# A change to a kernel

A Trainium2 kernel in raw Bass. Each change is traced through the code before it is run; then its result is given, and at the end why.

## The inputs

The reference program's inputs, by name, type and shape:

~~~text
x: float32 [8, 1024, 128]
adj: int32 [8, 1024, 1024]
L0_gnn_W: float32 [128, 128]
L0_gnn_a: float32 [256, 1]
L0_ffn_gamma: float32 [128]
L0_ffn_beta: float32 [128]
L0_ffn_Wr: float32 [128, 8]
L0_ffn_br: float32 [8]
L0_ffn_W1: float32 [8, 128, 256]
L0_ffn_b1: float32 [8, 256]
L0_ffn_W2: float32 [8, 256, 128]
L0_ffn_b2: float32 [8, 128]
L1_gnn_a0: float32 [128]
L1_gnn_a1: float32 [128]
L1_gnn_a2: float32 [128]
L1_gnn_a3: float32 [128]
L1_ffn_Wr: float32 [128, 8]
L1_ffn_br: float32 [8]
L1_ffn_W1: float32 [8, 128, 128]
L1_ffn_b1: float32 [8, 128]
L1_ffn_g1: float32 [8, 128]
L1_ffn_be1: float32 [8, 128]
L1_ffn_m1: float32 [8, 128]
L1_ffn_v1: float32 [8, 128]
L1_ffn_W2: float32 [8, 128, 128]
L1_ffn_b2: float32 [8, 128]
L1_ffn_g2: float32 [8, 128]
L1_ffn_be2: float32 [8, 128]
L1_ffn_m2: float32 [8, 128]
L1_ffn_v2: float32 [8, 128]
L1_ffn_Wo: float32 [8, 128, 128]
L1_ffn_bo: float32 [8, 128]
~~~

## The kernel

This version passes the check below. Parts that the changes do not touch are left out, as marked.

~~~python
from contextlib import ExitStack
from itertools import accumulate
import concourse.bass as bass
from concourse import mybir
F32 = mybir.dt.float32
BF16 = mybir.dt.bfloat16
I32 = mybir.dt.int32
ALU = mybir.AluOpType
ACT = mybir.ActivationFunctionType
AX_X = mybir.AxisListType.X
P = 128
HALF = 512
# ... lines 13 to 35 left out
def program(nc, x, adj, p, out):
    B, N, D = x.shape
    NT = N // P
    E = p["L0_ffn_W1"].shape[0]
# ... lines 40 to 42 left out
    with ExitStack() as whole:
        sems = []
        def sem(name):
            sems.append(name)
            return whole.enter_context(nc.semaphore(name))
        def sb(name, shape, dt=F32, ctx=whole):
            return ctx.enter_context(nc.sbuf_tensor(name, shape, dt))
# ... lines 50 to 59 left out
        WIDE = P + 2 + E
        Wg = sb("Wg", [P, WIDE])
# ... lines 62 to 102 left out
        for n, k in names:
# ... lines 104 to 106 left out
            elif k == 1:
                src = src.rearrange("(o h) -> o h", o=1)
            loads.append((prow[at[n]:at[n] + k, :], src))
        with ExitStack() as ctx:
# ... lines 111 to 148 left out
            def _(dve):
                dve.wait_ge(gat_loaded, 96)
                nc.vector.tensor_scalar(Wg[:, P + 2:WIDE], Wr0[:, :], gb[:, 0:1], None, ALU.mult).then_inc(gat_loaded, 1)
# ... lines 152 to 202 left out
        with ExitStack() as ctx:
# ... lines 204 to 215 left out
            H = tile("H", [P, 2, NT, WIDE])
# ... lines 217 to 226 left out
            m1, m2, k1, dd, ex, s1 = (tile(n, [P, NT]) for n in ("m1", "m2", "k1", "dd", "ex", "s1"))
            CH = tile("CH", [P, NT + 1, E], BF16)
            NEXT = tile("NEXT", [P, E])
            AT = tile("AT", [P, 2, NT])
            before = tile("before", [P, P], BF16)
            mine, upto = tile("mine", [P, E]), tile("upto", [P, E])
            ip, ik = tile("ip", [P, 1], I32), tile("ik", [P, NB], I32)
            rowno, kth, hot = tile("rowno", [P, 1]), tile("kth", [P, NB]), tile("hot", [P, NB])
            pf, ef, used, got, rel = (tile(n, [P, 1]) for n in ("pf", "ef", "used", "got", "rel"))
            ubf, below = tile("ubf", [P, 1], BF16), tile("below", [P, E], BF16)
            taken, rest = tile("taken", [P, 1]), tile("rest", [P, 1])
            within, upto_k = tile("within", [P, 2]), tile("upto_k", [1, 2])
            stored_by, until, UNTIL = tile("stored_by", [1, 2, NB + 1]), tile("until", [1, 2, 2]), tile("UNTIL", [1, 4], I32)
            pick8, full = tile("pick8", [P, E]), tile("full", [P, 1])
            jrow, dest = tile("jrow", [P, 1]), tile("dest", [P, 1])
            tail, koff, kspare = tile("tail", [1, E], I32), tile("koff", [1, NB]), tile("kspare", [1, NB])
            var, half, diff, prod = (tile(n, [P, 2 * E]) for n in ("bn_var", "bn_half", "bn_diff", "bn_prod"))
            lcol, lone = tile("lcol", [P, 1]), tile("lone", [1, 1])
            T = [ctx.enter_context(nc.psum_tensor(f"T{i}", [P, N], F32)) for i in range(2)]
            O = ctx.enter_context(nc.psum_tensor("O", [P, N], F32))
            M = [ctx.enter_context(nc.psum_tensor(f"M{i}", [P, HALF], F32)) for i in range(2)]
            F1T = M[1][:, :].bitcast(BF16)
            mv_ready, inv_ready, dstep, xg_ready, kept, looked, spread_ready, xr_ready = (sem("a_" + n) for n in (
                "mv_ready", "inv_ready", "dve_step", "xg_ready", "kept", "looked", "spread_ready", "xr_ready"))
            xnt_ps, xnt_ready, elt_ps, x_added = ([sem(f"a_{n}{h}") for h in range(2)] for n in (
                "xnt_ps", "xnt_ready", "elt_ps", "x_added"))
            h_ps, h_ready = ([sem(f"a_{n}{k}") for k in range(3)] for n in ("h_ps", "h_ready"))
            root_ready, g_ps, g_ready, f2_ready, f1t_ps, f1r_ready, nm_ready, t_ready, r4_ready, y_ready, pr_ready = (
                sem("a_" + n) for n in ("root_ready", "g_ps", "g_ready", "f2_ready", "f1t_ps", "f1r_ready", "nm_ready", "t_ready", "r4_ready",
                                        "y_ready", "pr_ready"))
            hs_ready, pv_done, ex_ready, el_ready = (sem("a_" + n) for n in ("hs_ready", "pv_done", "ex_ready", "el_ready"))
            (lg_ps, lg_read, dd_ready, share_ready, ch_ready, rk_ps, rk_read, at_ready, cstep, masks, table_step,
             tail_ready, tails, zero_ready, before_ready) = (sem("b_" + n) for n in (
                 "lg_ps", "lg_read", "dd_ready", "share_ready", "ch_ready", "rk_ps", "rk_read", "at_ready", "const_step",
                 "masks", "table_step", "tail_ready", "tails", "zero_ready",
                 "before_ready"))
# ... lines 263 to 268 stand in the diff
            def part(name):
                return NMW[:, ends[name] - sizes[name]:ends[name]]
            XB = part("XB").rearrange("p (k t d) -> p k t d", k=3, t=4)
            XT, W1E, W2E, B1E, RS0 = (part(n).rearrange("p (k n) -> p k n", k=2) for n in ("XT", "W1E", "W2E", "B1E", "RS"))
            ST0, MV0 = (part(n).rearrange("p (t n) -> p t n", t=NT) for n in ("ST", "MV"))
            assert ends["RS"] <= HELD and RING * BLOCK == HELD and HC * BLOCK == N
            YB = NMW[:, HELD:2 * HELD].rearrange("p (k t d) -> p k t d", k=RING, t=4)
            GE = R4[:, :, :].rearrange("p q (c n) -> p q c n", c=HC)
            bN, bU, bY = ([t[:, h * HALF:(h + 1) * HALF] for h in range(2)] for t in (T[0], T[1], O))
            XP = [m[:, :] for m in M]
            turned, xt_ready, w1_ready, w2_ready, u_ready, ge_ready, out_ready, yb_ready = (sem("bb_" + n) for n in (
                "turned", "xt_ready", "w1_ready", "w2_ready", "u_ready", "g_ready", "y_ready", "yb_ready"))
            xb_loaded = [sem(f"bb_xb_loaded{q}") for q in range(3)]
            x0_step, x0_done = sem("bb_x0_step"), sem("bb_x0_done")
            X0_MEANS, X0_ROOT, X0_NORM, X0_TURNED, X0_READ = 1, 3, 5, 7, 9
            JOIN, NORM, TURN, LATE, ROWS_STEP = 27, 33, 35, 17, 2 * E + 1
            OTHERS, ROWS_FROM = RING + 1, RING + 1
            assert HC == 2 and NB == 39 and NT == 8 and ROWS_FROM + E < 18 and EARLY + 16 - 4 <= 24 < JOIN and RING + E // 2 == EARLY == RING + 4
            block = ctx.enter_context(nc.Block())
            THIRD = [(0, 3), (3, 6), (6, 8)]
            MH = [M[0], M[1], M[0]]
            def rows(b, t):
                return X[:, (b * NT + t) * P:(b * NT + t + 1) * P]
            @block.sync
            def _(sp):
                def load(b):
                    for t in range(NT):
                        sp.wait_ge(nm_ready, (b - 1) * NT + t + 1)
                        sp.wait_ge(looked, (b - 1) * NT // 2 + t // 2 + 1)
                        sp.dma_start(ADJ[:, t, :], adj[b, t * P:(t + 1) * P, :]).then_inc(adj_loaded[t], 16)
                def load_x(b, loaded):
                    sp.dma_start(X[:, b * N:(b + 1) * N].rearrange("p (t d) -> p t d", t=NT),
                                 x[b].rearrange("(t p) d -> p t d", p=P)).then_inc(loaded, 16)
                def keep(b):
                    sp.wait_ge(nm_ready, (b + 1) * NT)
                    if b >= 1:
# ... lines 305 to 354 left out
                def late(n):
# ... lines 356 to 362 left out
                    elif w == 3:
                        sp.dma_start(mask0[:, e * HALF:(e + 2) * HALF], kept_masks[0, :, e * HALF:(e + 2) * HALF]
                                     ).then_inc(late_loaded, 16)
                sp.wait_ge(t_ready, LAST * NT)
                sp.wait_ge(table_step, TAKEN)
                for k in range(NB):
# ... lines 369 to 375 left out
                    elif EARLY <= k < EARLY + 4:
                        for j in (2 * k - EARLY - RING, 2 * k - EARLY - RING + 1):
                            store(j)
                    elif k >= EARLY + 4:
# ... lines 380 to 385 left out
            def _(pool):
# ... lines 387 to 396 left out
                def keep_logits(b):
                    for k in range(3):
                        pool.wait_ge(h_ready[k], b + 1)
                    if b >= 3:
                        pool.wait_ge(lg_read, b - 2)
                    g_.tensor_copy(XG[:, b % 3, :, :], H[:, b % 2, :, P + 2:WIDE]).then_inc(xg_ready, 1)
                def root_r(b):
                    pool.wait_ge(spread_ready, b + 1)
                    g_.tensor_tensor(ROOT_R[:, b % 2, :], SPREAD_R[:, b % 2, :], half8, ALU.pow).then_inc(root_ready, 1)
                def norm_r(b):
                    pool.wait_ge(root_ready, b + 1)
                    if b >= 2:
                        pool.wait_ge(sent[b % 2], b // 2 * EACH)
                    for t in range(NT):
                        i = g_.tensor_scalar(XR[b % 2][:, t * P:(t + 1) * P], rows(b, t), LESS_R[:, b % 2, t:t + 1],
                                            ROOT_R[:, b % 2, t:t + 1], ALU.add, ALU.mult)
                    i.then_inc(xr_ready, 1)
                def send(b, kts):
                    for kt in kts:
                        if kt == 0:
                            pool.wait_ge(xr_ready, b + 1)
                            pool.wait_ge(at_ready, b + 1)
                        t = kt % NT
                        g_.indirect_dma_start(sorted_x, bass.IndirectOffsetOnAxis(ap=AT_I[b % 2][:, kt:kt + 1], axis=0),
                                             XR[b % 2][:, t * P:(t + 1) * P], None).then_inc(sent[b % 2], 16)
                g_.memset(EL[:, 0:P], 1.0 / P).then_inc(g_ready, 1)
                root(0)
                g_.memset(zero[:, :], 0.0).then_inc(zero_ready, 1)
                g_.memset(half[:, :], -0.5).then_inc(half_ready, 1)
                g_.affine_select(out=before[:, :], in_=ones[:, :], compare_op=ALU.is_gt, fill=0.0, base=0,
                                pattern=[[1, P]], channel_multiplier=-1).then_inc(before_ready, 1)
                op(g_.iota, ip[:, :], [[0, 1]], base=0, channel_multiplier=1)
                op(g_.iota, ik[:, :], [[1, NB]], base=0, channel_multiplier=0)
                g_.tensor_copy(pf[:, :], ip[:, :]).then_inc(masks, 1)
                g_.tensor_copy(kth[:, :], ik[:, :]).then_inc(masks, 1)
                keep_logits(0)
# ... lines 433 to 440 stand in the diff
                    elif sending >= 0:
                        pool.wait_ge(t_ready, g + 1)
                        k = (c - 1) % NT
                        send(sending, (2 * k, 2 * k + 1))
                    if c == 2 and b + 2 < B:
                        root(b + 2)
                    if c == 4 and b < LAST:
                        keep_logits(b + 1)
                    if c == 5 and b >= 1:
                        root_r(b - 1)
                        norm_r(b - 1)
                    if c == 7 and b == 1:
                        pool.wait_ge(half_ready, 1)
                        pool.wait_ge(var_ready, 2)
                        g_.tensor_tensor(var[:, :], var[:, :], half[:, :], ALU.pow).then_inc(half_ready, 1)
                def send_pair(b, k):
                    send(b, (2 * k, 2 * k + 1))
                def gather(b, t):
                    for k in range(2):
                        col = b * 2 * NT + k * NT + t
                        g_.indirect_dma_start((y0, y1)[b][:, k * NT + t, :], None, sorted_y,
                                             bass.IndirectOffsetOnAxis(ap=ROW_I[:, col:col + 1], axis=0)).then_inc(early, 16)
                send_pair(LAST - 1, 0)
                send_pair(LAST - 1, 1)
                root_r(LAST)
                norm_r(LAST)
                for k in range(2, NT):
                    send_pair(LAST - 1, k)
                for k in range(NT):
                    send_pair(LAST, k)
                pool.wait_ge(table_step, UNTIL_READY)
                for q in range(2):
                    stored = pool.value_load(UNTIL[0:1, q:q + 1], min_val=16 * EARLY // 2, max_val=16 * ((NB + 1 - q) // 2))
                    hold(pool, yb_stored[q], stored)
                pool.wait_ge(x0_step, ROWS_STEP)
                for t in range(NT):
                    pool.wait_ge(turned, 18 + t)
                    gather(0, t)
                pool.wait_ge(x0_done, X0_MEANS)
                g_.tensor_tensor(RS0[:, 0, :], MV0[:, :, 1], eps8, ALU.add).then_inc(x0_done, 1)
                pool.wait_ge(x0_done, X0_MEANS + 1)
                g_.tensor_tensor(RS0[:, 1, :], RS0[:, 0, :], half8, ALU.pow).then_inc(x0_done, 1)
                for q in range(2):
                    stored = pool.value_load(UNTIL[0:1, 2 + q:3 + q], min_val=16 * EARLY // 2, max_val=16 * ((NB + 1 - q) // 2))
                    hold(pool, yb_stored[q], stored)
                pool.wait_ge(early, 16 * 2 * NT)
                for t in range(NT):
                    if 34 + t <= NB:
                        pool.wait_ge(turned, 34 + t)
                    gather(1, t)
            @block.tensor
            def _(pe):
                def turn_x(b, h):
                    if b < 3:
                        pe.wait_ge((x_first, x_second, x_third)[b], 16)
                    elif b == 3:
                        pe.wait_ge(x_rest, 16 * (B - 3))
# ... lines 498 to 504 stand in the diff
                        if b == 3:
                            pe.wait_ge(pcol_step, 2)
                    for t in range(4 * h, 4 * h + 4):
                        i = pe.transpose(M[h][:, t % 4 * P:(t % 4 + 1) * P], rows(b, t), ident[:, :])
                    i.then_inc(xnt_ps[h], 1)
                def project(b, k):
                    pe.wait_ge(xnt_ready[k > 0], b + 1)
                    if k == 0:
                        pe.wait_ge(xnt_ready[1], b + 1)
                    elif k == 2:
                        pe.wait_ge(h_ready[0], b + 1)
                    first, end = THIRD[k]
                    for t in range(first, end):
                        i = pe.matmul(MH[k][:, (t - first) * WIDE:(t - first + 1) * WIDE], XNT[:, t * P:(t + 1) * P], Wg[:, :],
                                      start=True, stop=True)
                    i.then_inc(h_ps[k], 1)
                def turn_f1(b):
                    pe.wait_ge(f2_ready, b + 1)
                    if b >= 2:
                        pe.wait_ge(x_added[1], b - 1)
                    for t in range(NT):
                        i = pe.transpose(F1T[0:3, t * P:(t + 1) * P], F3[:, t, :], identb[:, :])
                    i.then_inc(f1t_ps, 1)
                def turn_el(b, h):
                    pe.wait_ge(el_ready, 2 * b + h + 1)
                    if h == 0 and b + 2 < B:
                        pe.wait_ge(h_ready[2], b + 3)
                    elif h == 0:
# ... lines 533 to 538 stand in the diff
                        i = pe.transpose(M[h][:, t % 4 * P:(t % 4 + 1) * P], EL[:, t * P:(t + 1) * P], ident[:, :])
                    i.then_inc(elt_ps[h], 1)
                def route(b, tiles):
                    pe.wait_ge(x_added[0], b + 1)
                    for t in tiles:
                        i = pe.matmul(M[0][:, t * E:(t + 1) * E], EL[:, t * P:(t + 1) * P], Wg[:, P + 2:WIDE], start=True, stop=True)
# ... lines 545 to 552 stand in the diff
                        i = pe.matmul(RK[:, (t + 1) * E:(NT + 1) * E].rearrange("p (l e) -> p l e", e=E), ones[:, :],
                                      CH[:, t:t + 1, :].to_broadcast([P, later, E]), start=False, stop=(t == NT - 1))
                    i.then_inc(rk_ps, 1)
                def logits(g):
                    b, c = g // NT, g % NT
                    if c == 0:
                        pe.wait_ge(f1r_ready, b + 1)
                    if g >= 2:
                        pe.wait_ge(y_ready, g - 1)
                    t = T[g % 2]
                    for h in range(2):
                        for r in range(4 * h, 4 * h + 4):
                            if c == 0:
                                pe.wait_ge(nm_ready, b * NT + r + 1)
                            pe.matmul(t[:, r * P:(r + 1) * P], NM[:, b % 2, r, c * P:(c + 1) * P],
                                      identb[:, :], start=(r % 4 == 0), stop=False)
                        i = pe.matmul(t[:, h * HALF:(h + 1) * HALF], ones[:, :], F1R[:, b % 2, h * HALF:(h + 1) * HALF],
                                      start=False, stop=True)
                    i.then_inc(t_ready, 1)
                def attend(g, halves=(0, 1)):
                    b, c = g // NT, g % NT
                    pe.wait_ge(hs_ready, g + 1)
                    for h in halves:
                        if c == 0:
                            if b >= 1:
                                pe.wait_ge(el_ready, 2 * b - 1 + h)
                            pe.matmul(O[:, h * HALF:(h + 1) * HALF], ones[:, :], one_row[:, :], start=True, stop=False)
                        pe.matmul(O[:, h * HALF:(h + 1) * HALF], HS[:, g % 3, :], Y[:, g % 4, h * HALF:(h + 1) * HALF],
                                  start=False, stop=(c == NT - 1)).then_inc(pv_done, 1)
                pe.wait_ge(g_ready, 2)
                pe.matmul(T[0][:, 0:WIDE], EL[:, 0:P], Wg[:, :], start=True, stop=True)
                pe.matmul(T[0][:, WIDE:WIDE + E], EL[:, P:2 * P], Wr0[:, :], start=True, stop=True).then_inc(g_ps, 1)
                for h in range(2):
                    turn_x(0, h)
                pe.wait_ge(g_ready, 3)
                for k in range(3):
                    project(0, k)
                turn_f1(0)
                for g in range(G):
                    b, c = g // NT, g % NT
                    logits(g)
                    if c == 1 and b < LAST:
                        for h in range(2):
                            turn_x(b + 1, h)
                    if c == 2 and b < LAST:
                        for k in range(2):
# ... lines 599 to 604 stand in the diff
                    if c == 5 and b >= 1:
                        route(b - 1, range(0, 4))
                    if c == 6 and b < LAST:
                        turn_f1(b + 1)
                    if c == 7 and b == 1:
                        pe.wait_ge(f1r_ready, 3)
                        pe.wait_ge(par_loaded, 16 * len(loads))
# ... lines 612 to 619 stand in the diff
                        pe.matmul(M[1][:, 0:1], before[:, :], ubf[:, :], start=True, stop=True).then_inc(table_step, 1)
                    if b == LAST and c == 2:
                        pe.wait_ge(table_step, 3)
                        pe.matmul(M[0][0:1, 0:EARLY], rel[:, :], hot[:, 0:EARLY], start=True, stop=True)
                        pe.matmul(M[0][0:1, EARLY:2 * EARLY], ef[:, :], hot[:, 0:EARLY], start=True, stop=True
                                  ).then_inc(table_step, 1)
                    if c == 5 and b >= 1:
                        route(b - 1, range(4, NT))
                TB, TC, PL = M[0][:, 0:1 + E], M[1][:, 0:5 * NB + 2], M[1][:, HALF // 2:HALF // 2 + P]
                def turn(k):
                    pe.wait_ge(xb_loaded[k % 3], 16 * (k // 3 + 1))
                    if k < 2:
                        pe.wait_ge(y_ready, G - 1)
                    for t in range(4):
                        j = pe.transpose(bN[k % 2][:, t * P:(t + 1) * P], XB[:, k % 3, t, :], ident[:, :])
                    j.then_inc(turned, 1)
                def result(k):
                    q = k % 2
                    pe.wait_ge(ge_ready, 2 * k + 2)
                    pe.wait_ge(w2_ready, k + 1)
                    if k >= 2:
                        pe.wait_ge(yb_ready, k - 1)
                    else:
                        pe.wait_ge(el_ready, 2 * B)
                    for c in range(HC):
                        for t in range(4):
                            j = pe.matmul(bY[q][:, t * P:(t + 1) * P], GE[:, q, c, t * P:(t + 1) * P], W2E[:, q, c * P:(c + 1) * P],
                                          start=(c == 0 and t == 0), stop=(c == HC - 1 and t == 3))
                    j.then_inc(out_ready, 1)
                def work(k):
                    q = k % 2
                    pe.wait_ge(xt_ready, k + 1)
                    pe.wait_ge(w1_ready, k + 1)
                    if k == 0:
                        pe.wait_ge(y_ready, G)
# ... lines 655 to 685 left out
                rank(LAST - 1)
                for k in range(NB):
# ... lines 688 to 698 left out
                    if k == 3:
                        rank(LAST)
# ... lines 701 to 708 left out
            def _(act):
                def copy_xnt(b, h):
# ... lines 711 to 713 left out
                    nc.scalar.copy(XNT[:, h * HALF:(h + 1) * HALF], M[h][:, :]).then_inc(xnt_ready[h], 1)
                def copy_h(b, k):
# ... lines 716 to 720 left out
                    nc.scalar.copy(H[:, b % 2, first:end, :].rearrange("p t d -> p (t d)"), MH[k][:, 0:(end - first) * WIDE]
                                   ).then_inc(h_ready[k], 1)
                def relu(g):
                    b, c = g // NT, g % NT
                    act.wait_ge(t_ready, g + 1)
# ... lines 726 to 844 left out
            def _(dve):
# ... lines 846 to 852 left out
                def convert(b, t):
                    dve.wait_ge(adj_loaded[t], 16 * (b + 1))
                    if t == 0 and b >= 2:
                        dve.wait_ge(t_ready, (b - 1) * NT)
# ... lines 857 to 881 left out
                def parts(b):
                    for k in range(3):
                        dve.wait_ge(h_ready[k], b + 1)
# ... lines 885 to 897 left out
                def copy_f1(b):
                    dve.wait_ge(f1t_ps, b + 1)
                    if b >= 2:
                        dve.wait_ge(t_ready, (b - 1) * NT)
# ... lines 902 to 916 left out
                def elu(b):
                    for h in range(2):
                        dve.wait_ge(ex_ready, 2 * b + h + 1)
                        el = EL[:, h * HALF:(h + 1) * HALF]
                        v.scalar_tensor_tensor(out=el, in0=el, scalar=1.0, in1=O[:, h * HALF:(h + 1) * HALF], op0=ALU.min,
                                               op1=ALU.max).then_inc(el_ready, 1)
                def add(b):
                    for h in range(2):
                        dve.wait_ge(elt_ps[h], b + 1)
                        xb = X[:, b * N + h * HALF:b * N + (h + 1) * HALF]
                        v.scalar_tensor_tensor(out=xb, in0=M[h][:, :], scalar=-1.0, in1=xb, op0=ALU.add,
                                               op1=ALU.add).then_inc(x_added[h], 1)
                def first_max(logits, top, onehot, number):
                    op(v.tensor_reduce, top[:, :], logits, AX_X, ALU.max)
                    op(v.tensor_tensor, Q[:, :, :], logits, wide(top[:, :]), ALU.is_equal)
                    op(v.tensor_tensor, Q[:, :, :], Q[:, :, :], order[:, :].unsqueeze(1).to_broadcast([P, NT, E]), ALU.mult)
                    op(v.tensor_reduce, k1[:, :], Q[:, :, :], AX_X, ALU.max)
                    v.tensor_copy(number, k1[:, :])
                    op(v.tensor_tensor, onehot, Q[:, :, :], wide(k1[:, :]), ALU.is_equal)
                def choose_first(b):
                    dve.wait_ge(lg_ps, b + 1)
                    dve.wait_ge(xg_ready, b + 1)
                    v.tensor_tensor(LG[:, :, :], M[0][:, 0:NT * E].rearrange("p (t e) -> p t e", e=E), XG[:, b % 3, :, :], ALU.add
                                    ).then_inc(lg_read, 1)
                    dve.wait_ge(lg_read, b + 1)
                    dve.wait_ge(root_ready, b + 1)
                    op(v.tensor_tensor, LG[:, :, :], LG[:, :, :], wide(ROOT_R[:, b % 2, :]), ALU.mult)
                    op(v.tensor_tensor, LG[:, :, :], LG[:, :, :], br0[:, :].unsqueeze(1).to_broadcast([P, NT, E]), ALU.add)
                    first_max(LG[:, :, :], m1, OH1[:, :, :], CHOSEN[:, b * 2 * NT:b * 2 * NT + NT])
                def choose_second(b):
                    op(v.scalar_tensor_tensor, out=L2[:, :, :], in0=OH1[:, :, :], scalar=-1e30, in1=LG[:, :, :],
                       op0=ALU.mult, op1=ALU.add)
                    first_max(L2[:, :, :], m2, OH2[:, :, :], CHOSEN[:, b * 2 * NT + NT:(b + 1) * 2 * NT])
                    v.tensor_tensor(CH[:, 0:NT, :], OH1[:, :, :], OH2[:, :, :], ALU.add).then_inc(ch_ready, 1)
                    v.tensor_tensor(dd[:, :], m2[:, :], m1[:, :], ALU.subtract).then_inc(dd_ready, 1)
# ... lines 952 to 958 stand in the diff
                    dve.wait_ge(rk_read, b + 1)
                    for k, oh in enumerate((OH1, OH2)):
                        op(v.tensor_tensor, Q[:, :, :], SEAT[:, :, :], oh[:, :, :], ALU.mult)
                        op(v.tensor_reduce, AT[:, k, :], Q[:, :, :], AX_X, ALU.add)
                    v.tensor_copy(ROW[:, b * 2 * NT:(b + 1) * 2 * NT], AT[:, :, :].rearrange("p k t -> p (k t)"))
                    if b >= 2:
                        dve.wait_ge(sent[q], b // 2 * EACH)
                    v.tensor_copy(AT_I[q][:, :], AT[:, :, :].rearrange("p k t -> p (k t)")).then_inc(at_ready, 1)
                def shares(b):
                    dve.wait_ge(dd_ready, 2 * b + 2)
                    op(v.tensor_scalar, s1[:, :], ex[:, :], 1.0, None, ALU.add)
                    op(v.reciprocal, s1[:, :], s1[:, :])
                    v.tensor_copy(SHARE[:, b * 2 * NT:b * 2 * NT + NT], s1[:, :])
                    v.tensor_tensor(SHARE[:, b * 2 * NT + NT:(b + 1) * 2 * NT], ex[:, :], s1[:, :], ALU.mult
                                    ).then_inc(share_ready, 1)
                def block_rows():
                    dve.wait_ge(masks, 2)
                    op(v.tensor_reduce, mine[:, :], ident[:, :].rearrange("p (j e) -> p e j", e=E), AX_X, ALU.add)
                    op(v.tensor_tensor, pick8[:, :], mine[:, :], order[:, :], ALU.mult)
                    op(v.tensor_reduce, got[:, :], pick8[:, :], AX_X, ALU.add)
                    op(v.tensor_scalar, upto[:, :], order[:, :], got[:, :], None, ALU.is_lt)
                    op(v.tensor_scalar, ef[:, :], got[:, :], -1.0, float(E), ALU.mult, ALU.add)
                    op(v.tensor_tensor, jrow[:, :], pf[:, :], ef[:, :], ALU.subtract)
                    op(v.tensor_scalar, jrow[:, :], jrow[:, :], float(BLOCK // E), None, ALU.mult)
                    op(v.scalar_tensor_tensor, out=rowno[:, :], in0=ef[:, :], scalar=float(SEATS), in1=jrow[:, :],
                       op0=ALU.mult, op1=ALU.add)
                    for b in range(2):
                        v.tensor_scalar(within[:, b:b + 1], jrow[:, :], (b + 1.0) * N, None, ALU.is_lt)
                    op(v.tensor_scalar, rel[:, :], rowno[:, :], -float(SPARE), None, ALU.add)
                    op(v.tensor_scalar, koff[:, :], kth[0:1, :], float(BLOCK), None, ALU.mult)
                def full_blocks():
                    op(v.tensor_tensor, pick8[:, :], mine[:, :], NEXT[:, :], ALU.mult)
                    op(v.tensor_reduce, got[:, :], pick8[:, :], AX_X, ALU.add)
                    op(v.tensor_scalar, got[:, :], got[:, :], -float(BLOCK), None, ALU.add)
                    op(v.tensor_tensor, full[:, :], got[:, :], rowno[:, :], ALU.is_ge)
                    v.tensor_copy(ubf[:, :], full[:, :]).then_inc(table_step, 1)
                def take_full():
                    dve.wait_ge(table_step, 2)
                    op(v.tensor_copy, got[:, :], M[1][:, 0:1])
                    v.tensor_scalar(hot[:, 0:EARLY], kth[:, 0:EARLY], got[:, :], full[:, :], ALU.is_equal, ALU.mult
                                    ).then_inc(table_step, 1)
                def list_full():
                    dve.wait_ge(table_step, TAKEN - 1)
                    v.tensor_reduce(taken[:, :], hot[:, 0:EARLY], AX_X, ALU.add)
                    v.tensor_scalar(FROM[:, 0:EARLY], M[0][0:1, 0:EARLY], float(SPARE), None, ALU.add)
                    v.tensor_copy(EXPERT[:, 0:EARLY], M[0][0:1, EARLY:2 * EARLY]).then_inc(table_step, 1)
                TB, TC, PL = M[0][:, 0:1 + E], M[1][:, 0:5 * NB + 2], M[1][:, HALF // 2:HALF // 2 + P]
# ... lines 1006 to 1046 left out
                def variances():
                    dve.wait_ge(pcol_step, 1)
                    v.tensor_copy(pcol[:, :], M[1][:, 0:R]).then_inc(pcol_step, 1)
                    dve.wait_ge(pcol_step, 2)
                    for k in range(2):
                        v.tensor_scalar(var[:, k * E:(k + 1) * E], col(f"v{k + 1}"), BN_EPS, None, ALU.add).then_inc(var_ready, 1)
                def batch_norms():
                    dve.wait_ge(half_ready, 2)
                    for k in range(2):
                        u, w = diff[:, k * E:(k + 1) * E], prod[:, k * E:(k + 1) * E]
                        s, t = bn[:, 2 * k * E:(2 * k + 1) * E], bn[:, (2 * k + 1) * E:(2 * k + 2) * E]
                        op(v.tensor_tensor, u, col(f"b{k + 1}"), col(f"m{k + 1}"), ALU.subtract)
                        op(v.tensor_tensor, s, col(f"g{k + 1}"), var[:, k * E:(k + 1) * E], ALU.mult)
                        op(v.tensor_tensor, w, u, s, ALU.mult)
                        v.tensor_tensor(t, w, col(f"be{k + 1}"), ALU.add)
                dve.wait_ge(g_ready, 1)
                v.tensor_scalar(EL[:, P:2 * P], EL[:, 0:P], gb[:, 1:2], float(P), ALU.mult, ALU.mult).then_inc(g_ready, 1)
                dve.wait_ge(g_ps, 1)
                v.tensor_tensor(Wg[:, :], Wg[:, :], T[0][:, 0:WIDE], ALU.subtract)
                v.tensor_tensor(br0[:, :], br0[:, :], T[0][:, WIDE:WIDE + E], ALU.add).then_inc(g_ready, 1)
                dve.wait_ge(x_first, 16)
                stats(0)
                op(v.memset, F1R[:, :, :], 0.0)
                v.memset(one_row[:, :], 1.0 / P)
                for e in range(E):
                    v.memset(NEXT[:, e:e + 1], float(e * SEATS))
                v.memset(CH[:, :, :], 0.0)
                v.memset(stored_by[:, :, :], 0.0)
                for t in range(NT - 3):
                    convert(0, t)
                parts(0)
                convert(0, NT - 3)
                copy_f1(0)
                for t in range(NT - 2, NT):
                    convert(0, t)
                for g in range(G):
                    b, c = g // NT, g % NT
                    if c == 3 and b >= 1:
                        elu(b - 1)
# ... lines 1086 to 1092 stand in the diff
                    if c == 0 and b == 0:
                        dve.wait_ge(x_second, 16)
                        stats(1)
                    if c == STATS and b + 2 < B:
                        if b == 0:
                            dve.wait_ge(x_third, 16)
                        elif b == 1:
                            dve.wait_ge(x_rest, 16 * (B - 3))
                        stats(b + 2)
                    if b == LAST and c == 1:
                        take_full()
                    if b == LAST and c == 2:
                        list_full()
                    if c == 3 and b == 0:
                        block_rows()
                    if c == 2 and b >= 2:
                        shares(b - 2)
                    if c == 4 and b >= 1:
                        add(b - 1)
                    if c == 4 and b < LAST:
                        parts(b + 1)
                    if c == 5 and b >= 1:
                        stats_r(b - 1)
                    if c == 6 and b < LAST:
                        copy_f1(b + 1)
                    if b < LAST:
                        for t in (((), (), (), (0, 1), (2, 3), (4, 5), (6,), (7,)) if b == 0 else ((0,), (), (1, 2, 3), (4, 5), (), (6,), (7,), ()))[c]:
                            convert(b + 1, t)
                    if c == 6 and b >= 1:
                        choose_first(b - 1)
                    if c == 7 and 1 <= b < LAST:
                        choose_second(b - 1)
                    if c == 7 and b == 1:
                        variances()
                    if c == 7 and b == 2:
# ... lines 1128 to 1247 left out
        def edge_attention(kinds, ctx, pre):
# ... lines 1249 to 1266 left out
            M = ctx.enter_context(nc.psum_tensor(pre + "M", [P, HALF], F32))
            (mv_ready, rs_ready, xn_ready, dstep, pstep, xt_ps, xt_ready, made, t_ready, t_read, acc_ready, r4_ready, y_ready,
             shift_ready, pr_ready, pv_done, x_added, xb_ready, next_mv_ready, next_rs_ready, next_xn_ready, nt_ps, nt_ready,
             ft_ready, row_ready, joined) = (either(n) for n in (
                 "mv_ready", "rs_ready", "xn_ready", "dve_step", "pool_step", "xt_ps", "xt_ready", "made", "t_ready",
# ... lines 1272 to 1334 left out
            def _(pe):
                def turn_x(b, h, second=False):
# ... lines 1337 to 1339 left out
                    elif reached(b, 2):
                        hold(pe, nt_ready, 2 * b - 2)
                    for t in range(4):
                        i = pe.transpose(M[:, t * P:(t + 1) * P], XN[:, bass.ts(4 * h + t, P)], ident[:, :])
                    i.then_inc(xt_ps, 1)
                def turn_next(b, h, turned):
# ... lines 1346 to 1350 left out
                    for t in range(4):
                        i = pe.transpose(M[:, t * P:(t + 1) * P], XNN[:, bass.ts(4 * h + t, P)], ident[:, :])
                    i.then_inc(nt_ps, 1)
                def scores(b, r):
                    g = b * NT + r
                    hold(pe, made, g + 1)
                    for k in range(K):
# ... lines 1358 to 1365 left out
                        i.then_inc(t_ready, 1)
# ... lines 1367 to 1384 left out
                def batch(b, first, last):
                    for r in range(NT):
# ... lines 1387 to 1391 left out
                        elif not first:
# ... lines 1393 to 1395 left out
                        elif not first:
# ... lines 1397 to 1411 left out
            def _(act):
                def copy_xt(b, h):
                    act.wait_ge(xt_ps, 2 * b + h + 1)
                    wait(act, t_ready, (b - 1) * NT * K)
                    wait(act, made, (b - 1) * NT)
                    nc.scalar.copy(XT[:, bass.ds((b % 2) * N + h * HALF, HALF)], M[:, :]).then_inc(xt_ready, 1)
                def copy_next(b, h):
                    act.wait_ge(nt_ps, 2 * b + h + 1)
                    nc.scalar.copy(XTN[:, bass.ds(b * N + h * HALF, HALF)], M[:, :]).then_inc(nt_ready, 1)
                def relu(b, r):
                    g = b * NT + r
                    wait(act, y_ready, g - 1)
                    if K > 1:
                        act.wait_ge(t_ready, g * K + 1)
# ... lines 1426 to 1428 left out
                    else:
                        act.wait_ge(t_ready, g + 1)
# ... lines 1431 to 1443 left out
                def batch(b, first, last):
                    for r in range(NT):
# ... lines 1446 to 1450 left out
                        elif not first:
# ... lines 1452 to 1465 left out
            def _(dve):
                step = Count()
                def make(b, r):
# ... lines 1469 to 1471 left out
                    wait(dve, t_ready, (g - 1) * K)
# ... lines 1473 to 1479 left out
                def shift(b, r):
                    g = b * NT + r
                    for k in range(1, K):
                        hold(dve, t_read, g * K + k)
                        dve.wait_ge(t_ready, g * K + k + 1)
# ... lines 1485 to 1530 left out
                def batch(b, first, last):
                    for r in range(NT):
# ... lines 1533 to 1537 left out
                        elif not first:
# ... lines 1539 to 1541 left out
                        elif not first:
# ... lines 1543 to 1568 left out
        def one_kind(ctx):
# ... lines 1570 to 1583 left out
            M = ctx.enter_context(nc.psum_tensor("f_M", [P, HALF], F32))
# ... lines 1585 to 1592 left out
            (mv_ready, rs_ready, xn_ready, dstep, pstep, m_ps, m_read, xta_ready, t_ready, r4_ready, y_ready, pr_ready,
             pv_done, x_added, next_mv_ready, next_rs_ready, next_xn_ready, ft_ready, joined) = (either(n) for n in (
                 "mv_ready", "rs_ready", "xn_ready", "dve_step", "pool_step", "xt_ps", "xt_ready", "made", "t_ready",
# ... lines 1596 to 1603 left out
            def turn_at(b, r):
# ... lines 1605 to 1614 left out
                elif r in (0, 6, 7):
# ... lines 1616 to 1632 left out
            def _(pool):
# ... lines 1634 to 1657 left out
                for b in range(B):
                    for r in range(NT):
                        if b + 2 < B:
# ... lines 1661 to 1663 left out
                            pool.wait_ge(t_ready, b * NT + r + 1)
# ... lines 1665 to 1674 left out
            def _(pe):
                def turn(use):
# ... lines 1677 to 1680 left out
                    for t in range(4 * h, 4 * h + 4):
                        src = XNN[:, t * P:(t + 1) * P] if kind == "n" else xn(b)[:, t * P:(t + 1) * P]
                        i = pe.transpose(M[:, t % 4 * P:(t % 4 + 1) * P], src, ident[:, :])
                    i.then_inc(m_ps, 1)
                def scores(g):
# ... lines 1686 to 1696 left out
                    pe.matmul(T[g % 2][:, HALF:N], xta(b)[:, r * P:(r + 1) * P], xt(b)[:, HALF:N], start=True, stop=True
                              ).then_inc(t_ready, 1)
# ... lines 1699 to 1733 left out
            def _(act):
                def copy_turned(use):
# ... lines 1736 to 1739 left out
                    else:
                        dst = XT[:, b % 2, h * HALF:(h + 1) * HALF]
                        if b >= 3:
                            act.wait_ge(t_ready, (b - 1) * NT)
                            act.wait_ge(xta_ready, 2 * b - 4)
                    nc.scalar.copy(dst, M[:, :]).then_inc(m_read, 1)
                def relu(g):
                    act.wait_ge(t_ready, g + 1)
# ... lines 1748 to 1777 left out
            def _(dve):
# ... lines 1779 to 1816 left out
                def join(b, tiles):
                    for k in range(2):
                        for t in tiles:
                            if k == 0 and b == 1:
                                dve.wait_ge(early, 32 * 2 * NT)
                            elif k == 0:
# ... lines 1823 to 1848 left out
                def weigh(b):
                    for h in range(2):
                        dve.wait_ge(m_read, nth["x", b, h] + 1)
                        if b >= 3:
                            dve.wait_ge(t_ready, (b - 1) * NT)
# ... lines 1854 to 1856 left out
                def prepare(b, r):
# ... lines 1858 to 1865 left out
                    elif b < LAST:
# ... lines 1867 to 1895 left out
        with ExitStack() as ctx:
# ... lines 1897 to 1908 left out
            U1, U2, Y, M = ([ctx.enter_context(nc.psum_tensor(f"e{n}{i}", [P, HALF], F32)) for i in range(2)]
                            for n in ("U1", "U2", "Y", "M"))
# ... lines 1911 to 1944 left out
            def _(pe):
# ... lines 1946 to 1967 left out
                def turn_x(h):
                    pe.wait_ge(xn_ready, h + 1)
                    for t in range(4 * h, 4 * h + 4):
                        i = pe.transpose(M[h][:, t % 4 * P:(t % 4 + 1) * P], XNN[:, t * P:(t + 1) * P], ident[:, :])
# ... lines 1972 to 1982 left out
                def turn_w():
# ... lines 1984 to 1987 left out
                    for h in range(2):
                        for t in range(4):
                            i = pe.transpose(M[h][0:E, t * P:(t + 1) * P], W8[:, 4 * h + t, :], ident[:, :])
# ... lines 1991 to 1999 left out
                def bias():
                    for h in range(2):
                        pe.wait_ge(m_read, 3 + h)
                        for t in range(4):
                            i = pe.matmul(M[h][:, t * P:(t + 1) * P], WT8[:, (4 * h + t) * P:(4 * h + t + 1) * P], bo1[:, :],
# ... lines 2005 to 2053 left out
            def _(dve):
# ... lines 2055 to 2061 left out
                def last_norm():
# ... lines 2063 to 2075 left out
                    for h in range(2):
                        dve.wait_ge(m_ps, h + 1)
                        v.tensor_copy(XTN[:, LAST * N + h * HALF:LAST * N + (h + 1) * HALF], M[h][:, :]).then_inc(m_read, 1)
# ... lines 2079 to 2096 left out
                def copy_shares():
                    dve.wait_ge(w3t_ps, 1)
                    v.tensor_copy(WT3[0:3 * E, :], W3T[0:3 * E, 0:N]).then_inc(wt3_ready, 1)
                    for h in range(2):
                        dve.wait_ge(m_ps, 3 + h)
                        v.tensor_copy(WT8[:, h * HALF:(h + 1) * HALF], M[h][0:E, :]).then_inc(m_read, 1)
                    for k in range(6):
                        copy_spread(k)
                    for h in range(2):
                        dve.wait_ge(m_ps, 5 + h)
                        v.tensor_copy(BIAS[:, h * HALF:(h + 1) * HALF], M[h][:, :]).then_inc(m_read, 1)
# ... lines 2108 to 2155 left out
~~~

## The check

Each version is built for the chip and then run in the instruction-level simulator with its race detector on. The run must end, and the outputs must be finite and agree with the reference within bounds. A version can fail by a data race, a semaphore race, a deadlock, NaN or inf, wrong values, a read of memory that it has not written, or a refusal by the build. The simulator fills memory that was never written with NaN and refuses most reads of bytes that still belong to an earlier tile.

## Change 1, to the kernel above

~~~diff
--- before.py
+++ after.py
@@ -263,6 +263,11 @@
             largest_step, pcol_step, var_ready, half_ready = (sem(n) for n in (
                 "largest_step", "pcol_step", "var_ready", "half_ready"))
             LAST, G, STATS = B - 1, B * NT, 1
+            RK_AT = 3 * WIDE
+            def late_rank(b):
+                return 2 <= b < LAST - 1
+            def ranks_of(b):
+                return M[1][:, RK_AT:RK_AT + (NT + 1) * E] if late_rank(b + 2) else M[0][:, 0:(NT + 1) * E]
             sizes = {"XB": 3 * BLOCK, "XT": 2 * BLOCK, "W1E": 2 * HID, "W2E": 2 * HC * P, "B1E": 2 * HC, "ST": NT * 6,
                      "MV": NT * 2, "RS": NT * 2}
             ends = dict(zip(sizes, accumulate(sizes.values())))
@@ -433,8 +438,25 @@
                 root(1)
                 for g in range(G):
                     b, c = g // NT, g % NT
+                    if b == LAST - 2 and c >= 4:
+                        pairs = [(b - 2, k) for k in ((0, 1), (2,), (3, 4), (5, 6))[c - 4]]
+                    elif late_rank(b) and c >= 4:
+                        pairs = [(b - 2, c - 4)]
+                    elif 3 <= b < LAST - 1:
+                        pairs = [(b - 3, c + 4)]
+                    elif b == LAST - 1 and c == 0:
+                        pairs = [(b - 3, NT - 1)]
+                    elif b == LAST - 1:
+                        pairs = [(b - 2, c - 1)]
+                    else:
+                        pairs = []
                     sending = b - 2 - (c == 0)
-                    if sending == LAST - 2:
+                    if b < LAST:
+                        if pairs:
+                            pool.wait_ge(t_ready, g + 1)
+                        for n, k in pairs:
+                            send(n, (2 * k, 2 * k + 1))
+                    elif sending == LAST - 2:
                         pool.wait_ge(t_ready, g + 1)
                         if c <= NT // 2:
                             send(sending, range(4 * c - 4, 4 * c))
@@ -498,7 +520,7 @@
                     if h == 0:
                         if b >= 1:
                             pe.wait_ge(h_ready[2], b)
-                        if b >= 3:
+                        if b >= 3 and not late_rank(b - 1):
                             pe.wait_ge(rk_read, b - 2)
                     elif b >= 1:
                         pe.wait_ge(f1r_ready, b)
@@ -533,6 +555,8 @@
                         pe.wait_ge(rk_read, b)
                     elif b + 2 < B:
                         pe.wait_ge(h_ready[1], b + 3)
+                        if late_rank(b + 1):
+                            pe.wait_ge(rk_read, b)
                     elif b == LAST:
                         pe.wait_ge(x_added[1], b)
                     for t in range(4 * h, 4 * h + 4):
@@ -545,8 +569,11 @@
                     if tiles[-1] == NT - 1:
                         i.then_inc(lg_ps, 1)
                 def rank(b):
+                    pe.wait_ge(before_ready, 1)
                     pe.wait_ge(ch_ready, b + 1)
-                    RK = M[0]
+                    if late_rank(b + 2):
+                        pe.wait_ge(h_ready[1], b + 4)
+                    RK = ranks_of(b)
                     pe.matmul(RK[:, 0:(NT + 1) * E], before[:, :], CH[:, :, :], start=True, stop=False)
                     for t in range(NT):
                         later = NT - t
@@ -599,6 +626,8 @@
                             project(b + 1, k)
                     if c == 3 and b < LAST:
                         project(b + 1, 2)
+                    if c == 3 and late_rank(b):
+                        rank(b - 2)
                     if c == 4 and b >= 1:
                         for h in range(2):
                             turn_el(b - 1, h)
@@ -612,8 +641,7 @@
                         pe.transpose(M[1][:, 0:R], prow[:, :], ident[0:R, 0:R]).then_inc(pcol_step, 1)
                     if g >= 3:
                         attend(g - 3)
-                    if c == 0 and b >= 2:
-                        pe.wait_ge(before_ready, 1)
+                    if c == 0 and b >= LAST - 1:
                         rank(b - 2)
                     if b == LAST and c == 1:
                         pe.wait_ge(table_step, 1)
@@ -952,7 +980,7 @@
                 def seat(b):
                     q = b % 2
                     dve.wait_ge(rk_ps, b + 1)
-                    RK = M[0]
+                    RK = ranks_of(b)
                     op(v.tensor_tensor, SEAT[:, :, :], RK[:, 0:NT * E].rearrange("p (t e) -> p t e", e=E),
                        NEXT[:, :].unsqueeze(1).to_broadcast([P, NT, E]), ALU.add)
                     v.tensor_tensor(NEXT[:, :], NEXT[:, :], RK[:, NT * E:(NT + 1) * E], ALU.add).then_inc(rk_read, 1)
@@ -1086,7 +1114,7 @@
                     shift(g)
                     if g >= 1:
                         share(g - 1)
-                    if c == 0 and b >= 2:
+                    if c == (3 if late_rank(b) else 0) and b >= 2:
                         seat(b - 2)
                         if b == LAST:
                             full_blocks()
~~~

### Trace

1. Hunks in order.
   - Constants: `RK_AT = 3 * WIDE`, `late_rank`, `ranks_of` (M[1] columns or M[0]).
   - Pool loop: a new table of send pairs; `t_ready` waited only when pairs exist, for b < LAST.
   - `turn_x`, h = 0: the `rk_read` wait is dropped when `late_rank(b - 1)`.
   - `turn_el`, h = 1: a new `rk_read` wait.
   - `rank`: `before_ready` moved in, a new `h_ready[1]` wait, RK from `ranks_of`.
   - PE loop: `rank(b - 2)` at c = 3 for late b, otherwise at c = 0 for b >= LAST - 1.
   - `seat`: RK from `ranks_of`, called at c = 3 for late b.

2. Sizes. NB = 39 equals 4B + 7 for BLOCK 512 and E = 8, so B = 8, LAST = 7, G = 64. WIDE = 138 and RK_AT = 414. RK is 9 * 8 = 72 columns, ending at 486, inside the 512 of M[1]. `late_rank` holds for b = 2..5, so ranks 0..3 use M[1] and ranks 4..7 use M[0]. PE calls rank 0..3 at b = 2..5, c = 3, ranks 4 and 5 at b = 6 and 7, c = 0, and ranks 6 and 7 in the tail. Each runs once in ascending order, and `seat` resolves the same bank.

3. Does rank in M[1] collide with projection data? `project(b+1, 1)` fills columns 0..413 of M[1]; ACT reads them in `copy_h(b+1, 1)`. The first rank matmul has start=True. The Trainium skill's PSUM page says this clears the bank's written-bits, not its data, and that two engines must not share a bank and quadrant at once. For loop b = 3, rank(1) waits `h_ready[1] >= 5`. Copies for batches 0..4 give exactly 5, and batch 4 is `project(b+1, 1)`, so ACT has left the bank. The first rank matmul covers all 72 columns, and the rest add with start=False, with nothing between them in M[1]. No projection group is still open, since each had stop=True.

4. Who overwrites RK in M[1]? The next writer is `turn_el(b-1, 1)` at c = 4. With n = b - 1 it tests `late_rank(n + 1)`, which is `late_rank(b)`, and waits `rk_read >= n`. At b = 2 that is 1, given by seat(0); at b = 5 it is 4, given by seat(3). In `seat` the first read is an `op` step and the second carries the `rk_read` increment, both in DVE order. `turn_f1` and `turn_x(.., 1)` come later on PE. At b = 6, rank(4) is in M[0], and `turn_x(7, 0)` keeps `rk_read >= 5`, since `late_rank(6)` is false. At b = 7, `turn_el(6, 0)` falls under the h = 0 wait `rk_read >= 6`, which is seat(5).

5. The dropped wait: what else did it protect? M[0] holds the router logits of batch b-2, written by `route` at c = 5 of loop b-1 and read by `choose_first(b-2)` on DVE at g = 8b-2. Formerly rank at c = 0 waited `ch_ready`, placing that read before `turn_x(b+1, 0)` at g = 8b+1. Now `turn_x` waits only `h_ready[2]`, which predates `route`. Is M[0] overwritten while DVE reads it?
   - `attend(8b-3)` at PE g = 8b needs `share(8b-3)`, which stands in DVE iteration 8b-2 ahead of `choose_first`. It does not close this.
   - `logits(8b)` needs `y_ready >= 8b-1`, also too early.
   - `logits(8b+1)`, issued just before `turn_x`, waits `y_ready >= 8b`, the signal for tile 8b-1.

6. The last item needs the owner of `y_ready`. The increment is left out. `attend` reads Y under `hs_ready`, and the names separate `r4_ready`, `y_ready` and `pr_ready`. ACT's relu in the sibling routine waits on `y_ready` before reusing its buffer, so the producer appears to be the DVE `shift(g)`. Then `shift(8b-1)` stands in DVE iteration 8b-1, after `choose_first(b-2)`, whose `dve.wait_ge(lg_read, b + 1)` makes DVE wait for the read to complete. Numerically for b = 2: the read is at g = 14, shift(15) follows, and PE at g = 17 needs `y_ready >= 16`. That orders it, on an inferred owner.

7. Deadlock around c = 3. At b = 2, g = 19, PE does logits(19) (shift 17 needed), project(3, 2) (`h_ready[0] >= 4`), then rank(0): `ch_ready >= 1` from g = 15 and `h_ready[1] >= 4`. DVE at g = 19 does elu(1), shift, share(18), then seat(0). elu(1) needs ACT's exp of O after attend(15), issued by PE at g = 18. `attend(16)` follows rank and needs el_ready from elu(1), which precedes seat. No printed cycle. ACT's place for `copy_h(b+1, 1)` is left out; it would hang only if placed behind relu of tile 8b+4. The matmuls it copies are issued at c = 2, and PE already demands its sibling copy 0 at c = 3.

8. CH and the choice masks. `choose_second(b-1)` rewrites CH at c = 7 of loop b; seat(b-2) at c = 3 has already waited `rk_ps`, so rank's reads are finished. OH1 is rewritten at c = 6, also after seat. `shares(b-2)` at c = 2 now runs before seat, but touches only ex, s1 and SHARE.

9. Pool table by hand.
   - b = 2: c 4..7 send (0, 0..3).
   - b = 3: c 0..3 send (0, 4..7), c 4..7 send (1, 0..3).
   - b = 4: (1, 4..7), then (2, 0..3).
   - b = 5: (2, 4..7), then (3, 0,1), (3, 2), (3, 3,4), (3, 5,6).
   - b = 6: (3, 7), then (4, 0..6).
   - b = 7: c = 0 has sending = 4, k = 7, giving (4, 7). c 1..4 send the sixteen columns of batch 5. Batches 6 and 7 follow.

   Every pair is sent once, with k = 0 first, so the `xr_ready` and `at_ready` waits run for each batch.

10. Are XR and AT_I reused too early or awaited for ever? norm_r(2) at b = 3, c = 5 needs every send of batch 0, issued by c = 3. norm_r(3) at b = 4 needs batch 1, norm_r(4) at b = 5 needs batch 2, both issued by c = 3. norm_r(5) at b = 6, c = 5 needs (3, 7) from c = 0. norm_r(6) needs (4, 7) from b = 7, c = 0. seat(2) at b = 4, c = 3 needs batch 0; seat(3) at b = 5 needs (1, 7), issued at b = 4, c = 3; seat(4) at b = 6, c = 0 needs (2, 7) from b = 5; seat(5) at b = 7 needs (3, 7). Thresholds are full sums of 256 per batch, and the next batch using that semaphore cannot send before its own seat. No early fill.

11. Pool first-send waits: batch 0 at b = 2, c = 4 needs seat(0) at c = 3; batch 4 at b = 6, c = 1 needs seat(4) at c = 0. The `t_ready` wait vanishes only at b = 2, c = 1..3, where root(4) runs; roots 2 and 3 had no such wait. The body of `root` is left out. `keep_logits` has explicit waits on `h_ready` and `lg_read`.

12. Weighing. Bank geometry, counts and the send table all agree. The riskiest access is `turn_x(b+1, 0)` writing M[0] after the router logits, closed by `pe.wait_ge(y_ready, g - 1)` in `logits` at g = 8b+1 if DVE owns that semaphore. The remaining exposure is that owner and ACT's unseen placement of copy 1. The forecast is a pass.

Verdict before the run: it passes the check (chance of passing: 84 in 100).

### Result

The version passed the check.

## Why change 1 passed

A near version failed with a data race:

~~~text
PsumBankConflict: PSUM bank conflict (core 0): Activation READ(M1) and the earlier PE WRITE(M1) both use PSUM bank 7, partitions 0-31, and nothing orders them: the earlier instruction is PE instruction #344 and engine Activation is only synchronized with PE instructions through #329.
Prior Instruction I-3239 :  PE Matmult wait:S[b_ch_ready]>=1 out=[dt.float32@M1_set+414:[[512, 128], [1, 72]]] in=[dt.bfloat16@CH_set:[[72, 128], [1, 72]], dt.bfloat16@before_set:[[128, 128], [1, 128]]] start_tensor_calc=True stop_tensor_calc=False tile_size=(128, 128) tile_position=(0, 0) 
[cut]
~~~

From that version to this one:

~~~diff
--- before.py
+++ after.py
@@ -572,4 +572,6 @@
                     pe.wait_ge(before_ready, 1)
                     pe.wait_ge(ch_ready, b + 1)
+                    if late_rank(b + 2):
+                        pe.wait_ge(h_ready[1], b + 4)
                     RK = ranks_of(b)
                     pe.matmul(RK[:, 0:(NT + 1) * E], before[:, :], CH[:, :, :], start=True, stop=False)
~~~

The easiest place to break was `rank(b - 2)` in its new bank. Ranks 0 to 3 now write M[1] from column 414 (3 * 138), 72 columns wide. They run at c = 3, one step after `project(b + 1, 1)` fills columns 0 to 413 of that bank. ACT copies those out in `copy_h`.

The columns are disjoint but the bank is shared, and the Trainium skill's PSUM page forbids two engines in one bank and quadrant at once, even at different addresses. `pe.wait_ge(h_ready[1], b + 4)` closes this. For `rank(0)` it asks for 4, the copy of batch 3.

The near version differs only by lacking that wait. Its message names I-3239, a PE Matmult at `M1_set+414` with 72 columns and only `b_ch_ready>=1`, which is `rank(0)`'s first matmul. It conflicts with an Activation READ(M1) on bank 7. The reading instruction is cut off and is likely the `copy_h` of batch 3, k = 1.

On the other side, `pe.wait_ge(rk_read, b)` in `turn_el` at h = 1 holds back the next overwrite until `seat` has read.

On a chip. No chip run of this version is shown, and a pass in the simulator leaves that open.

The trace in hindsight. The forecast was right. Step 3 decided it: it asked about the ACT copy in M[1] and closed it with `h_ready[1] >= 5` for `rank(1)`, the wait the near version lacks.

Step 5 is false in "Now `turn_x` waits only `h_ready[2]`": at `turn_x(3, 0)` the code also waits `x_rest` for 16 * 5 = 80, a load wait that does not alter the finding.

Step 6 inferred the owner of `y_ready`, and step 7 left ACT's placement of `copy_h` open. Steps 10 and 11 touch left-out values, `EACH` and the body of `root`. The pass shows no race or hang from these in the simulator, but does not show who increments `y_ready`. Step 12 ranked `turn_x` above the bank the near version broke.

To carry over. When a matmul result is moved into spare columns of a PSUM bank that another engine still reads, check for a wait on that read before the first matmul, because disjoint columns of one bank and quadrant still conflict.
